# A change to a kernel

A Trainium2 kernel in raw Bass. Each change is traced through the code before it is run; then its result is given, and at the end why.

## The inputs

From the reference program:

~~~python
kernel_name = 'mk_early_fusion_embed_d1_tok_img256_r4_73974f'
~~~

The reference program's inputs, by name, type and shape:

~~~text
x: float32 [64, 64, 64, 3]
x_txt: int32 [64, 77]
L0_tok_fc0_w: float32 [3, 32]
L0_tok_fc0_b: float32 [32]
L0_tok_ln0_g: float32 [32]
L0_tok_ln0_b: float32 [32]
L0_tok_w1r: float32 [4, 32, 32, 12, 12]
L0_tok_w1i: float32 [4, 32, 32, 12, 12]
L0_tok_w2r: float32 [4, 32, 32, 12, 12]
L0_tok_w2i: float32 [4, 32, 32, 12, 12]
L0_tok_conv_w: float32 [4, 32, 32]
L0_tok_conv_b: float32 [4, 32]
L0_tok_ln_g: float32 [4, 32]
L0_tok_ln_b: float32 [4, 32]
L0_tok_fc1_w: float32 [32, 128]
L0_tok_fc1_b: float32 [128]
L0_tok_fc2_w: float32 [128, 64]
L0_tok_fc2_b: float32 [64]
L0_tok_fc3_w: float32 [64, 1]
L0_tok_fc3_b: float32 [1]
L0_txt_token_emb: float32 [8000, 64]
L0_txt_instr_emb: float32 [1024, 64]
L0_txt_arg_emb: float32 [1024, 64]
L0_txt_gamma: float32 [64]
L0_txt_beta: float32 [64]
L0_attn_W_qkv: float32 [192, 64]
L0_attn_W_proj: float32 [64, 64]
L0_attn_b_proj: float32 [64]
L0_attn_temperature: float32 [1]
L0_ffn_route_id: int32 [64]
L0_ffn_Wi: float32 [128, 64]
L0_ffn_bi: float32 [128]
L0_ffn_Wr: float32 [2, 16, 128, 128]
L0_ffn_br: float32 [2, 16, 128]
L0_ffn_Ws: float32 [2, 1, 128, 128]
L0_ffn_bs: float32 [2, 1, 128]
L0_ffn_Wo: float32 [64, 128]
L0_ffn_bo: float32 [64]
~~~

## The kernel

This version passes the check below. Parts that the changes do not touch are left out, as marked.

~~~python
import numpy as np
import concourse.bass as bass
from concourse import mybir
from contextlib import ExitStack, nullcontext
F32 = mybir.dt.float32
I32 = mybir.dt.int32
ALU = mybir.AluOpType
ACT = mybir.ActivationFunctionType
AX = mybir.AxisListType
IMGS, Y, X, C = 64, 64, 64, 32
PAIRS = IMGS // 2
KX, KYH = 12, 12
KY = 2 * KYH
MODES = KYH * KX
LAYERS = 4
CH = C // 2
STEM = 0
COUPLES = PAIRS // 2
TRIG = 2 * KX
EPS = 1e-5
TXT = 77
TOK = Y + TXT
TH = (TXT + 1) // 2
GATHERS = 8
XCH = 4
WCH = MODES // COUPLES
ROWBUFS = 6
def at_least(eng, sem, value):
    if isinstance(value, int) and value <= 0:
        return
    eng.wait_ge(sem, value)
def waits_apart(eng, passed):
    eng.sem_inc(passed, 1)
# ... lines 34 to 44 left out
def behind(i, p, j, lag, per):
    n, j = divmod(per * p + j - lag, per)
    i, p = i + n // 2, n % 2
    if isinstance(i, int) and not 0 <= i < COUPLES:
        return None
    return i, p, j
def token_network(nc, t, tokens):
    with ExitStack() as ctx:
        def sb(name, shape, dt=F32):
            return ctx.enter_context(nc.sbuf_tensor(name, shape, dt))
        def sem(name):
            return ctx.enter_context(nc.semaphore(name))
        h_dram = nc.dram_tensor("h_scratch", [PAIRS, 128, 16 * 128], F32).ap()
        g_dram = nc.dram_tensor("g_scratch", [KY, 2, IMGS, 2, 6 * CH * 2], F32).ap()
# ... lines 59 to 67 left out
        sq = [sb(f"sq{u}", [128, C + 1, 16]) for u in range(2)]
# ... lines 69 to 73 left out
        sums, root, inv, step = ([sb(f"{n}{h}", [128, 2, 16]) for h in range(2)] for n in ("sums", "root", "inv", "step"))
# ... lines 75 to 78 left out
        xin = [sb(f"xin{p}", [128, 2, 128]) for p in range(2)]
        spare = [tile[:].rearrange("p u c v r -> p (u c v r)") for tile in hp]
        by_pixel = lambda n: spare[1][:, 256 * n:256 * n + 256].rearrange("p (u k v r) -> p u k v r", u=2, k=XCH, v=2)
        xp, hx = [by_pixel(p) for p in range(2)], [by_pixel(2 + p) for p in range(2)]
        hxT = [spare[1][0:48, 1024 + 512 * h:1536 + 512 * h] for h in range(2)]
        asx = spare[0][:, 0:2 * KX * XCH * 2].rearrange("p (x k s) -> p x k s", k=XCH, s=2)
# ... lines 85 to 92 left out
        gbx = sb("gbx", [128, LAYERS, 2, C])
        dyi = sb("dyi", [128, 2, 32])
        ex = sb("ex", [128, 128])
        sgn = sb("sgn", [128, 1])
        side = sb("side", [128, 1])
        cw = sb("cw", [128, LAYERS, 2 * C])
        cwm = sb("cwm", [128, LAYERS, 2])
# ... lines 100 to 107 stand in the diff
        stem_gb = sb("stem_gb", [128, 4])
        fc1 = sb("fc1", [128, 128])
        fc1b = sb("fc1b", [128, 1])
        fc2 = sb("fc2", [128, 64])
        fc2b = sb("fc2b", [128, 1])
# ... lines 113 to 120 left out
        PAD = 64
        add = [a1[:, b, 0:PAD + TXT] for b in range(2)]
# ... lines 123 to 125 left out
        by_row = lambda flat: flat.rearrange("p (a n) -> p a n", n=64)
        a2_rows = [by_row(tile[:].rearrange("p u n -> p (u n)")) for tile in a2]
        rows1 = [(slice(0, C), by_row(a1[:].rearrange("p y n -> p (y n)"))), (slice(C, TH), a2_rows[0][:, 0:TH - C])]
        rows2 = [(slice(0, 9), a2_rows[0][:, 7:16]), (slice(9, 25), a2_rows[1]), (slice(25, TH), more)]
        ps = ctx.enter_context(nc.psum_tensor("ps", [128, 8, 512], F32))
# ... lines 131 to 137 stand in the diff
        a_ps = ps[:, 7, 0:8 * TRIG * 2]
        hx_ps, ax_ps, xk_ps = ps[0:48, 4, :], ps[:, 7, 0:XCH * TRIG * 2], ps[:, 7, 256:256 + MODES]
        xs_ps = ps[:, 5:7, 0:MODES]
        f1_ps, f2_ps, f3_ps = ps[:, 4:8, :], ps[:, 4:6, :], ps[:, 3, :]
        const_in = sem("const_in")
        late_in = sem("late_in")
        xin_ones = sem("xin_ones")
        small_step = sem("small_step")
        passed = sem("passed")
        zeroed = sem("zeroed")
        consts_ready = sem("consts_ready")
        xin_in = [sem(f"xin_in{p}") for p in range(2)]
        w_in = sem("w_in")
        w_mean = sem("w_mean")
        w_sub = sem("w_sub")
# ... lines 153 to 158 stand in the diff
        newton = sem("newton")
        dc_ready = sem("dc_ready")
        rstd_ready = sem("rstd_ready")
        norm_ready = sem("norm_ready")
        gain_ready = sem("gain_ready")
# ... lines 164 to 167 left out
        xp_in = [sem(f"xp_in{p}") for p in range(2)]
        hx_psr = sem("hx_psr")
# ... lines 170 to 172 left out
        a_psr = sem("a_psr")
# ... lines 174 to 195 left out
        txt_in = sem("txt_in")
        scan = sem("scan")
        idx_ready = sem("idx_ready")
        gathered = sem("gathered")
        tnorm = sem("tnorm")
# ... lines 201 to 211 stand in the diff
        def rank(s, g):
            return s * PAIRS + g
        def where(i, p, h, lag):
            c = behind(i, p, h, lag, 2)
            return c and (2 * c[0] + c[1], c[2])
# ... lines 217 to 220 left out
        def load_rows(eng, b, g, c):
            src = g_dram[:, c, bass.ds(2 * g, 2)].rearrange("k m b n -> k (m b n)")
            eng.dma_start(gin[64 * c:64 * c + KY].rearrange("k m s a c -> k (m s a c)"), src).then_inc(gt_in[b], 16)
            for n in range(2):
                eng.dma_start(gin[64 * c + 32:64 * c + 32 + KY, :, n].rearrange("k m a c -> k m (a c)"),
                              src.rearrange("k (m s n) -> k m s n", m=4, s=2)[:, :, 1 - n]).then_inc(gt_in[b], 16)
# ... lines 227 to 244 left out
        def _(sp):
            for dst, src in loads:
                sp.dma_start(dst[:], src[:]).then_inc(const_in, 16)
# ... lines 248 to 252 left out
            def load_xp(i, p):
                sp.dma_start(xp[p][:, :, 0:XCH - 1].rearrange("p u k v r -> p u (k v r)"), t["xp"][bass.ds(2 * i + p, 1)]
                             .rearrange("a p u n -> (a p) u n")).then_inc(xp_in[p], 16)
# ... lines 256 to 259 left out
            for dst, src in late_loads:
                sp.dma_start(dst[:], src[:]).then_inc(late_in, 16)
            for dst, name in ((state[:], "state"), (pos, "pos"), (txt_gb[:], "txt_gb")):
                sp.dma_start(dst, t[name]).then_inc(txt_in, 16)
            sp.wait_ge(zeroed, 1)
            def load_w(s, i):
                if not (isinstance(i, int) and i == 0 and isinstance(s, int) and s == 0):
# ... lines 267 to 279 left out
            def stem_step(i, p, h):
                g = 2 * i + p
                if behind(i, p, h, 0, 2):
                    if p == 0 and h == 0:
                        load_w(0, i)
                    if h == 1 and (nxt := behind(i, p, 0, -4, 2)):
                        sp.wait_ge(main_ready, 2 * rank(0, g) + 2)
# ... lines 287 to 293 stand in the diff
                    store_h(0, *c)
            each_step(sp, stem_step, 2, 2)
            def load_both(b, g):
                for c in range(2):
# ... lines 298 to 312 left out
            def layer_pass(s):
                between(s, False)
                def step(i, p, h):
# ... lines 316 to 318 left out
                    if nxt := where(i, p, h, -2):
                        sp.wait_ge(main_ready, 2 * rank(s, g) + h + 1)
# ... lines 321 to 331 left out
            def last_pass(s):
                between(s, True)
                def step(i, p, h):
                    g = 2 * i + p
                    if behind(i, p, h, 0, 2) and (nxt := where(i, p, h, -4)):
# ... lines 337 to 340 left out
                        sp.wait_ge(main_ready, 2 * rank(s, g) + h + 1)
# ... lines 342 to 356 left out
                    if isinstance(i, int) and i == COUPLES - 1 and p == 0 and h == 0:
# ... lines 358 to 361 left out
            with sp.Fori(1, LAYERS) as s:
                layer_pass(s)
            last_pass(LAYERS)
# ... lines 365 to 368 left out
        def _(pe):
            pe.wait_ge(const_in, NCONST)
            pe.wait_ge(consts_ready, CONSTS)
            def keep_awake(bank, columns, count):
                for _ in range(count):
                    if columns > 128:
                        moving = ident[:].unsqueeze(1).to_broadcast([128, columns // 128, 128])
                    else:
                        moving = ident[:, 0:columns]
# ... lines 378 to 391 stand in the diff
                if h == 0:
                    if is_last(s):
                        pe.wait_ge(zl_ready, 8 * g + 8)
                    else:
                        for c in range(2):
                            pe.wait_ge(zb_ready[c], rank(s, g) - PAIRS + 1)
                for u in range(2):
                    k = slice(64 * u, 64 * u + 2 * TRIG)
                    nc.tensor.matmul(main_ps(s, h, u), ex[k], zb[b][k, h, :],
                                     start=True, stop=False, skip_group_check=True, tile_position=(64 * u, 0))
            def conv(s, b, g, h):
                if is_last(s):
                    pe.wait_ge(h_in[b][h], 16 * ((LAYERS - 1) * PAIRS * (1 - b) + (g - b) // 2 + 1) if isinstance(g, int)
# ... lines 405 to 407 left out
                if isinstance(g, int) and g == 0 and h == 0:
                    pe.wait_ge(cw_ready, s)
                waits_apart(pe, passed)
                for r in range(8):
                    for u in range(2):
                        for m in range(2):
                            k = slice(64 * u, 64 * u + 64)
                            last = nc.tensor.matmul(main_ps(s, h, u)[64 * m:64 * m + 64, r:512:8],
                                                    hc[b][k, 8 * h + r, 64 * m:64 * m + 64], cwl[k],
                                                    start=False, stop=True, skip_group_check=True,
                                                    tile_position=(64 * u, 64 * m))
                last.then_inc(main_ready, 1)
# ... lines 420 to 427 left out
            def i1(s, g, first, end):
                if first == 0:
                    pe.wait_ge(gt_ready, rank(s, g) - PAIRS + 1)
                    pe.wait_ge(x_ready, PAIRS * s if isinstance(g, int) and g < 3 else rank(s, g) - 2)
# ... lines 432 to 436 left out
            def i1_last(b, g, h, e):
                if h == 0 and e == 0:
                    pe.wait_ge(gt_ready, rank(LAYERS, g) - PAIRS + 1)
# ... lines 440 to 445 left out
            def turn(s, b, g, h, k):
# ... lines 447 to 449 left out
                for a in range(4):
                    src = hp[b][:, :, :, :, 8 * h + 4 * k + a].rearrange("p u c v -> p (u c v)")
                    last = nc.tensor.transpose(t_mid[:, 128 * a:128 * a + 128], src, ident[:])
                last.then_inc(t_ready, 1)
            def turn_last(g, h, k):
                n = 4 * rank(LAYERS, g) + 2 * h
                pe.wait_ge(norm_ready, n + 2)
                pe.wait_ge(hc_ready, n + k)
                for a in range(4):
                    src = zt[h][:].rearrange("p u (n r) -> p (u n) r", r=8)[:, :, 2 * a + k]
                    last = nc.tensor.transpose(t_last[:, 128 * a:128 * a + 128], src, ident[:])
                last.then_inc(t_ready, 1)
            def f1(s, b, g, j):
# ... lines 463 to 465 left out
                for k in range(8):
                    for a in range(2):
                        for u in range(2):
                            row = 64 * a + 32 * u
                            last = nc.tensor.matmul(a_ps[row:row + 32, 2 * TRIG * k:2 * TRIG * k + 2 * TRIG],
                                                    hp[b][:, u, 8 * j + k].rearrange("p v r -> p (v r)"),
                                                    d1[:, a].rearrange("p x s -> p (x s)"),
                                                    start=True, stop=True, tile_position=(0, row))
                last.then_inc(a_psr, 1)
            def f2(s, b, g, m):
# ... lines 476 to 478 left out
                for a in range(6):
                    for c in range(2):
                        o = KY * (6 * m + a)
                        last = nc.tensor.matmul(x_ps[64 * c:64 * c + 64, o:o + KY],
                                                asb[b][:, KX * m + 2 * a + c].rearrange("y c s -> y (c s)"),
                                                cy[:], start=True, stop=True, tile_position=(0, 64 * c))
# ... lines 485 to 491 stand in the diff
                    last = nc.tensor.matmul(hx_ps[32 * q:32 * q + 16, 128 * a:128 * a + 128],
                                            hx[b].rearrange("p u k v r -> p (u k v) r")[:, :, 8 * h + r], ident[:],
                                            start=True, stop=True, tile_position=(0, 32 * q))
                last.then_inc(hx_psr, 1)
            def channels_out(g, h):
                pe.wait_ge(hx_ready, 2 * g + h + 1)
                at_least(pe, hc_ready, 4 * g + 2 * h)
                for q in range(2):
                    k = slice(32 * q, 32 * q + 16)
# ... lines 501 to 507 stand in the diff
                        for u in range(2):
                            row = 64 * a + 32 * u
                            last = nc.tensor.matmul(ax_ps[row:row + 32, 2 * TRIG * k:2 * TRIG * k + 2 * TRIG],
                                                    hx[b][:, u, k].rearrange("p v r -> p (v r)"),
                                                    d1[:, a].rearrange("p x s -> p (x s)"),
                                                    start=True, stop=True, tile_position=(0, row))
                last.then_inc(a_psr, 1)
            def f2_x(g):
                pe.wait_ge(a_ready, g + 1)
                for a in range(6):
                    for m in range(2):
                        for c in range(2):
                            row = 64 * m + 32 * c
                            last = nc.tensor.matmul(xk_ps[row:row + 2 * XCH, KY * a:KY * a + KY],
                                                    asx[:, KX * m + 2 * a + c].rearrange("y k s -> y (k s)"),
                                                    cy[:], start=True, stop=True, tile_position=(0, row))
                last.then_inc(xk_psr, 1)
            def modes_out(g):
                pe.wait_ge(xk_ready, g + 1)
                at_least(pe, x_ready, g)
                for m in range(2):
                    k = slice(64 * m, 64 * m + 32 + 2 * XCH)
                    last = nc.tensor.matmul(xs_ps[:, m, :], f0x[k, 1, :], xk[k], start=True, stop=True, tile_position=(64 * m, 0))
                last.then_inc(x_psr, 1)
            def stem():
# ... lines 533 to 550 left out
                pe.sem_inc(a_psr, 3 * PAIRS)
# ... lines 552 to 635 left out
            def fc1_rows(g, h, k):
                n = 4 * g + 2 * h + k
                pe.wait_ge(hc_ready, 4 * PAIRS * LAYERS + n + 1)
# ... lines 639 to 701 left out
        def _(act):
            act.wait_ge(const_in, NCONST)
            act.wait_ge(consts_ready, CONSTS)
            def square(s, g, h, u):
                q = 2 * rank(s, g) + h
                act.wait_ge(main_ready, q + 1)
                at_least(act, var_ready, 2 * q + u - 1)
                if is_last(s):
                    dst = sql[u][:, :, 0:C, :].rearrange("p v c r -> p v (c r)")
                else:
                    dst = sq[u][:, 0:C, :].rearrange("p (v c) n -> p v (c n)", v=2)
                nc.scalar.activation(dst, main_ps(s, h, u).rearrange("p (v n) -> p v n", v=2), ACT.Square
                                     ).then_inc(sq_ready, 1)
            def gelu(s, g, h, u):
                if u == 0 and h == 0:
                    act.wait_ge(a_psr, 4 * rank(s, g))
# ... lines 718 to 722 left out
            def hc_copy(s, g, h, k):
# ... lines 724 to 726 left out
                dst = ho[h][:, 4 * k:4 * k + 4].rearrange("p a n -> p (a n)")
                if s is STEM:
                    nc.scalar.activation(dst, ps[:, 2 + k, :], ACT.Identity, bias=stem_gb[:, 1:2], scale=stem_gb[:, 0:1]
                                         ).then_inc(hc_ready, 1)
# ... lines 731 to 737 stand in the diff
                nc.scalar.activation(ho[h][:, 4 * k:4 * k + 4].rearrange("p a n -> p (a n)"), t_last, ACT.Identity,
                                     bias=lnp[:, 1:2], scale=lnp[:, 0:1]).then_inc(hc_ready, 1)
            def a_copy(s, b, g, j):
                act.wait_ge(a_psr, 4 * rank(s, g) + j + 1)
# ... lines 742 to 747 left out
            def x_copy(s, g):
                act.wait_ge(x_psr, rank(s, g) + 1)
                dst = xsb[:, :, bass.ds(2 * g, 2)]
                if s is STEM:
                    nc.scalar.activation(dst, xs_ps.rearrange("p m k -> p k m"), ACT.Copy, scale=stem_gb[:, 2:3]).then_inc(x_ready, 1)
                else:
                    nc.scalar.copy(dst, x_ps.rearrange("p (m k) -> p k m", m=2)).then_inc(x_ready, 1)
            def coefficients(s, g, n):
                if n == 0:
                    act.wait_ge(gt_in[0], 96 * (rank(s, g) - PAIRS + 1))
                dst, src = gt[0][:, :, :, n, :], gin[:, :, n].rearrange("k m a c -> k c m a")
                if n == 0:
                    nc.scalar.copy(dst, src)
                else:
                    nc.scalar.activation(dst, src, ACT.Copy, scale=side[:]).then_inc(gt_ready, 1)
            def hx_copy(g, h):
                act.wait_ge(hx_psr, 2 * g + h + 1)
                at_least(act, t_ready, 4 * g + 2 * h - 2)
                nc.scalar.copy(hxT[h], hx_ps).then_inc(hx_ready, 1)
            def ax_copy(g):
                act.wait_ge(a_psr, g + 1)
                at_least(act, xk_psr, g)
                nc.scalar.copy(asx.rearrange("p x k s -> p k x s"), ax_ps.rearrange("p (k x s) -> p k x s", k=XCH, s=2)
                               ).then_inc(a_ready, 1)
            def xk_copy(g):
                act.wait_ge(xk_psr, g + 1)
                at_least(act, x_psr, g)
                nc.scalar.copy(xk, xk_ps).then_inc(xk_ready, 1)
# ... lines 776 to 784 stand in the diff
                        stem_root(g, h)
                    if out:
                        hc_copy(STEM, *out, 1)
                    if h == 1 and (c := where(i, p, h, 2)):
                        ax_copy(c[0])
                    if c := where(i, p, h, 2):
                        hx_copy(*c)
                    if h == 0 and (c := where(i, p, h, 3)):
                        xk_copy(c[0])
                    if h == 1 and (c := where(i, p, h, 4)):
# ... lines 795 to 800 stand in the diff
                    if here:
                        square(s, here[0], 0, 0)
                    if older:
                        hc_copy(s, older[0], 1, 1)
                    if here:
                        square(s, here[0], 0, 1)
# ... lines 807 to 837 left out
            def mix(s):
                for e in range(KY // 2):
                    stored(act, s, e)
                    act.wait_ge(mix_ready, KY // 2 * (s - 1) + e + 1)
                    nc.scalar.copy(gs[e % ROWBUFS][:, :, 1], by_group(ps[:, 2 * (e % 4) + 1, 0:KX * C])).then_inc(gs_ready[1], 1)
# ... lines 843 to 847 left out
            def conv_weights(s):
                act.wait_ge(main_ready, 2 * PAIRS * s)
                nc.scalar.copy(cwl[:], cw[:, bass.ds(s - 1, 1)].rearrange("p a n -> p (a n)")).then_inc(cw_ready, 1)
# ... lines 851 to 874 left out
            act.sem_inc(hp_ready, 4 * PAIRS)
# ... lines 876 to 885 left out
            for h in range(2):
                act.wait_ge(h_out[h], 16 * PAIRS * LAYERS)
            last_pass(LAYERS)
        @block.vector
        def _(dve):
            def text_rows():
# ... lines 892 to 909 left out
                for half in range(2):
                    k, r, w = TH * half, slice(64 * half, 64 * half + 64), TH if half == 0 else TXT - TH
                    for m, src in enumerate((state[r, k:k + w], add[b][r, PAD + k:PAD + k + w], args[r, k:k + w])):
                        v.tensor_copy(idx[r, m, 0:w], src).then_inc(idx_ready, 1)
# ... lines 914 to 921 left out
            def text_sum():
                v, wide, link = nc.vector, [128, TH, 64], chained(0)
                dve.wait_ge(gathered, 16 * 3 * TH)
                for rows in (rows1, rows2):
                    link(*[v.tensor_tensor(emb[:, piece], emb[:, piece], tile, ALU.add) for piece, tile in rows])
                link(v.tensor_reduce(tstat[:], emb[:], axis=AX.X, op=ALU.add))
                link(v.tensor_scalar(tstat[:], tstat[:], 1.0 / 64, None, ALU.mult))
                link(v.tensor_tensor(emb[:], emb[:], tstat[:].unsqueeze(2).to_broadcast(wide), ALU.subtract))
            def text_squares():
                v, link = nc.vector, chained(TNORM - 8)
                link(*[v.tensor_tensor(tile, emb[:, piece], emb[:, piece], ALU.mult) for piece, tile in rows1])
                link(*[v.tensor_reduce(tstat[:, piece], tile, axis=AX.X, op=ALU.add) for piece, tile in rows1])
                link(v.tensor_scalar(tstat[:], tstat[:], 1.0 / 64, EPS, ALU.mult, ALU.add))
            def text_end(n):
                v, wide = nc.vector, [128, TH, 64]
                if n == 0:
                    dve.wait_ge(trstd_ready, 1)
                    v.tensor_tensor(emb[:], emb[:], tstat[:].unsqueeze(2).to_broadcast(wide), ALU.mult).then_inc(tnorm, 1)
                if n == 1:
                    dve.wait_ge(tnorm, TNORM - 2)
                    v.tensor_tensor(emb[:], emb[:], txt_gb[:, 0:1, :].to_broadcast(wide), ALU.mult).then_inc(tnorm, 1)
                if n == 2:
                    dve.wait_ge(tnorm, TNORM - 1)
                    v.tensor_tensor(emb[:], emb[:], txt_gb[:, 1:2, :].to_broadcast(wide), ALU.add).then_inc(tnorm, 1)
            for p in range(2):
                nc.vector.memset(xin[p][:], 1.0).then_inc(xin_ones, 1)
            dve.wait_ge(const_in, NCONST)
# ... lines 949 to 955 stand in the diff
                dve.wait_ge(small_step, 2 * n + 1)
                nc.vector.tensor_scalar(mean, mean, 1.0 / C, None, ALU.mult).then_inc(small_step, 1)
# ... lines 958 to 963 stand in the diff
            for u in range(2):
                nc.vector.memset(sq[u][:, C:C + 1, :], C * EPS).then_inc(consts_ready, 1)
                nc.vector.memset(sql[u][:, :, C:C + 1, :], C * EPS).then_inc(consts_ready, 1)
            nc.vector.tensor_scalar(stem_gb[:, 3:4], stem_gb[:, 3:4], float(Y * X), None, ALU.mult).then_inc(consts_ready, 1)
            for gain in (gbx[:, :, 0, :], lnp[:, 0:1], stem_gb[:, 0:1], stem_gb[:, 2:3]):
                nc.vector.tensor_scalar(gain, gain, float(np.sqrt(C)), None, ALU.mult).then_inc(consts_ready, 1)
            nc.vector.memset(ps[:, 4:8, :], 0.0).then_inc(consts_ready, 1)
            dve.wait_ge(consts_ready, CONSTS - 1)
            nc.vector.tensor_scalar(cb[:], cb[:], float(Y * X), None, ALU.mult).then_inc(consts_ready, 1)
            dve.wait_ge(consts_ready, CONSTS)
# ... lines 974 to 984 stand in the diff
                else:
                    dst, src = var[u][:], sq[u][:].rearrange("p c n -> p n c")
                nc.vector.tensor_reduce(dst, src, axis=AX.X, op=ALU.add).then_inc(var_ready, 1)
            def normalise(s, g, h, u):
                n = 4 * rank(s, g) + 2 * h + u
                dve.wait_ge(rstd_ready, n + 1)
                if is_last(s):
                    dve.wait_ge(t_ready, 2 * (2 * rank(s, g) + h) - 2)
                    by_px = lambda tile: tile.rearrange("p (v c r) -> p v c r", v=2, c=C)
                    scale = rstd[u][:].rearrange("p (v r) -> p v r", v=2).unsqueeze(2).to_broadcast([128, 2, C, 8])
                else:
                    at_least(dve, hp_ready, n - 3)
# ... lines 997 to 1002 stand in the diff
                dve.wait_ge(root_ready, q + 1)
                v.reciprocal(inv[h][:], root[h][:]).then_inc(newton, 1)
                dve.wait_ge(newton, 4 * q + 1)
                v.tensor_tensor(step[h][:], inv[h][:], inv[h][:], ALU.mult).then_inc(newton, 1)
                dve.wait_ge(newton, 4 * q + 2)
# ... lines 1008 to 1025 stand in the diff
                z = zt[h][:, u].rearrange("p (c n) -> p c n", c=C)
                dve.wait_ge(norm_ready, 4 * rank(s, g) + 2 * h + u + 1)
                nc.vector.tensor_tensor(z, z, channels(s, 0).unsqueeze(2).to_broadcast([128, C, 16]), ALU.mult
                                        ).then_inc(gain_ready, 1)
            def bias(s, g, h, u):
                z = zt[h][:, u].rearrange("p (c n) -> p c n", c=C)
                dve.wait_ge(gain_ready, 4 * rank(s, g) + 2 * h + u + 1)
                nc.vector.tensor_tensor(z, z, channels(s, 1).unsqueeze(2).to_broadcast([128, C, 16]), ALU.add
# ... lines 1034 to 1044 left out
            def coefficients(b, g):
                dve.wait_ge(gt_in[b], 48 * (g - b) + 96 + 96 * (LAYERS - 1) * PAIRS * (1 - b))
                for n in range(2):
                    dst, src = gt[b][:, :, :, n, :], gin[:, :, n].rearrange("k m a c -> k c m a")
                    if n == 0:
                        nc.vector.tensor_copy(dst, src)
                    else:
                        nc.vector.tensor_scalar(dst, src, side[:], None, ALU.mult).then_inc(gt_ready, 1)
            def w_sum(s, i):
                dve.wait_ge(w_in, 16 * (COUPLES * s + i + 1))
                if not (isinstance(i, int) and i == 0 and s is STEM):
                    dve.wait_ge(w_cent, COUPLES * s + i)
                nc.vector.tensor_reduce(wmean[:], wsb[:, bass.ds(i * WCH, WCH)],
# ... lines 1058 to 1073 stand in the diff
                    couple(step, i, 2)
                text_rows()
# ... lines 1076 to 1081 stand in the diff
                    if old:
                        normalise(s, *old, 0)
                        gain(s, *old, 0)
                        bias(s, *old, 0)
                    if here:
                        reduce(s, *here, 0)
# ... lines 1088 to 1091 left out
                    if here:
                        reduce(s, *here, 1)
                def odd(i, p):
# ... lines 1095 to 1099 left out
                    if here:
                        reduce(s, *here, 0)
# ... lines 1102 to 1137 left out
            def out_copy(g, h, b):
# ... lines 1139 to 1141 left out
                nc.vector.tensor_scalar(hst[b][:, 512 * h:512 * h + 512], f3_ps, fc3b[:], None, ALU.add).then_inc(hst_ready, 1)
# ... lines 1143 to 1156 left out
            nc.vector.tensor_scalar(xsb[:, 0, :], xsb[:, 0, :], stem_gb[:, 3:4], None, ALU.add).then_inc(dc_ready, 1)
            dve.sem_inc(gain_ready, 4 * PAIRS)
# ... lines 1159 to 1173 left out
        def _(pool):
            nc.gpsimd.memset(gin[:], 0.0).then_inc(zeroed, 1)
            pool.wait_ge(const_in, NCONST)
            pool.wait_ge(consts_ready, CONSTS)
            def rstds(s, g, h, u):
                pool.wait_ge(var_ready, 4 * rank(s, g) + 2 * h + u + 1)
                nc.gpsimd.tensor_tensor(rstd[u][:], var[u][:], mhalf[:], ALU.pow).then_inc(rstd_ready, 1)
            def w_centre(s, i):
# ... lines 1182 to 1187 left out
                nc.gpsimd.tensor_scalar(wmean[:], wmean[:], 1.0 / C, None, ALU.mult).then_inc(w_sub, 1)
# ... lines 1189 to 1193 left out
                nc.gpsimd.tensor_tensor(chunk[:, :, 0, :], chunk[:, :, 0, :], sgn[:].unsqueeze(2).to_broadcast([128, WCH, C]),
                                        ALU.mult).then_inc(w_cent, 1)
# ... lines 1196 to 1210 left out
            def gather(first, count):
                for k, c in [divmod(n, TH) for n in range(first, first + count)]:
                    dst = emb[:, c, :] if k == 0 else [tile[:, c - at.start, :] for at, tile in (rows1, rows2)[k - 1]
                                                       if at.start <= c < at.stop][0]
                    nc.gpsimd.indirect_dma_start(
                        out=dst, out_offset=None, in_=t[("token_emb", "instr_emb", "arg_emb")[k]],
                        in_offset=bass.IndirectOffsetOnAxis(ap=idx[:, k, c:c + 1], axis=0)).then_inc(gathered, 16)
            stem()
            pool.sem_inc(rstd_ready, 4 * PAIRS)
# ... lines 1220 to 1227 left out
HEADS, HD = 8, 8
# ... lines 1229 to 1231 left out
def attention_and_experts(nc, t, tokens, out):
    with ExitStack() as ctx:
        def sb(name, shape, dt=F32):
            return ctx.enter_context(nc.sbuf_tensor(name, shape, dt))
        def sem(name):
            return ctx.enter_context(nc.semaphore(name))
# ... lines 1238 to 1284 left out
        ps = ctx.enter_context(nc.psum_tensor("pst", [128, 8, 512], F32))
# ... lines 1286 to 1338 left out
        loads = [(ident, "ident"), (wk, "wk"), (wq, "wq"), (wv, "wv"), (hmask, "hmask"), (temp, "temp"), (mask, "mask")]
# ... lines 1340 to 1347 left out
        def _(sp):
            for dst, name in loads:
                sp.dma_start(dst[:], t[name]).then_inc(t_const, 16)
# ... lines 1351 to 1357 left out
            for dst, name in expert_loads:
                sp.dma_start(dst[:], t[name]).then_inc(t_experts, 16)
# ... lines 1360 to 1380 left out
        def _(pe):
            pe.wait_ge(t_const, 16 * len(loads))
# ... lines 1383 to 1441 left out
            def back_o(i, p):
                g = num(i, p)
                pe.wait_ge(osb_ready, g + 1)
                pe.wait_ge(q_ready, min(g + 3, PAIRS) if isinstance(g, int) else g + 3)
# ... lines 1446 to 1517 left out
        def _(act):
            act.wait_ge(t_zero, 4)
            act.wait_ge(t_const, 16 * len(loads))
# ... lines 1521 to 1593 left out
        def _(dve):
# ... lines 1595 to 1605 left out
            dve.wait_ge(t_const, 16 * len(loads))
            nc.vector.tensor_scalar(hmask[:], hmask[:], temp[:], None, ALU.mult).then_inc(t_setup, 1)
            def norm(x, n, sq, st, mu, va, chain, base, va_ready, g, free):
                wide = [128, 3, 64]
                nc.vector.tensor_reduce(st[:], x[:], axis=AX.X, op=ALU.add).then_inc(chain, 1)
                dve.wait_ge(chain, base + 4 * g + 1)
                nc.vector.tensor_scalar(mu[:], st[:], 1.0 / 64, None, ALU.mult).then_inc(chain, 1)
                dve.wait_ge(chain, base + 4 * g + 2)
                free()
                nc.vector.tensor_tensor(n[:], x[:], mu[:].unsqueeze(2).to_broadcast(wide), ALU.subtract).then_inc(chain, 1)
                dve.wait_ge(chain, base + 4 * g + 3)
                nc.vector.tensor_tensor(sq[:], n[:], n[:], ALU.mult).then_inc(chain, 1)
                dve.wait_ge(chain, base + 4 * g + 4)
                nc.vector.tensor_reduce(va[:], sq[:], axis=AX.X, op=ALU.add).then_inc(va_ready, 1)
            def norm_end(n, rs, rs_ready, n_ready, g):
                dve.wait_ge(rs_ready, 2 * g + 2)
                nc.vector.tensor_tensor(n[:], n[:], rs[:].unsqueeze(2).to_broadcast([128, 3, 64]), ALU.mult).then_inc(n_ready, 1)
# ... lines 1623 to 1629 left out
            def with_mask(i, p, b):
# ... lines 1631 to 1634 left out
                nc.vector.tensor_tensor(tile[:].rearrange("p (a h) k -> p a h k", a=2),
                                        s_ps.rearrange("p a (h k) -> p a h k", h=4),
                                        mask[:, b, :].unsqueeze(1).unsqueeze(1).to_broadcast([128, 2, 4, KEYS]),
                                        ALU.add).then_inc(sm_ready, 1)
            def row_max(i, p, b):
# ... lines 1640 to 1643 left out
                nc.vector.tensor_reduce(mx[n][:], sm[n][:], axis=AX.X, op=ALU.max).then_inc(mx_ready, 1)
            def o_norm(i, p):
                g = num(i, p)
                dve.wait_ge(o_psr, 3 * g + 3)
                sums = o_ps.rearrange("p (c d) -> p c d", d=HD + 1)
                nc.vector.reciprocal(rden[:], sums[:, :, HD]).then_inc(rden_ready, 1)
                dve.wait_ge(rden_ready, g + 1)
                at_least(dve, oT_psr, g)
                nc.vector.tensor_tensor(osb[:].rearrange("p b (h d) -> p (b h) d", h=HEADS),
                                        sums[:, :, 0:HD], rden[:].unsqueeze(2).to_broadcast([128, 3 * HEADS, HD]),
                                        ALU.mult).then_inc(osb_ready, 1)
# ... lines 1655 to 1709 left out
        def _(pool):
            pool.wait_ge(t_setup, 6)
            def power(va, rs, va_ready, rs_ready, i, p):
# ... lines 1713 to 1715 left out
                nc.gpsimd.tensor_scalar(va[:], va[:], 1.0 / 64, EPS, ALU.mult, ALU.add).then_inc(rs_ready, 1)
                pool.wait_ge(rs_ready, 2 * g + 1)
                nc.gpsimd.tensor_tensor(rs[:], va[:], mh[:], ALU.pow).then_inc(rs_ready, 1)
            def keys(i, p, m):
# ... lines 1720 to 1723 left out
                wide = [128, HEADS // 2, TOK]
                nc.gpsimd.tensor_tensor(km[p][:, m], kT[:, m:m + 1, :].to_broadcast(wide), hmask[:].unsqueeze(2).to_broadcast(wide),
                                        ALU.mult).then_inc(km_ready, 1)
# ... lines 1727 to 1756 left out
def layouts(inp):
    f = lambda k: np.asarray(inp[k])
    out = {}
    x = f("x").reshape(PAIRS, 2, 2, 8, 2, 2, X, 3)
    out["x"] = x.transpose(0, 4, 3, 5, 7, 2, 1, 6).reshape(PAIRS, 2, 48, 2, 128)
    out["xp"] = x.transpose(0, 1, 6, 4, 7, 5, 2, 3).reshape(PAIRS, 128, 2, 96)
    wr, wi = (np.concatenate([f("L0_tok_w1" + a), f("L0_tok_w2" + a)], axis=3)
              .reshape(LAYERS, C, C, KY, 6, 2).transpose(0, 5, 1, 4, 3, 2) for a in "ri")
    w = np.empty((LAYERS, 2, C, 2, 6, KY, 2, C), np.float32)
    w[:, :, :, 0, ..., 0, :], w[:, :, :, 0, ..., 1, :] = wr, wi
# ... lines 1767 to 1783 stand in the diff
            for b in range(2):
                for n in range(2):
                    f0x[32 * n + 8 * a + 2 * k + b, 0, a, :, b] = f4[k]
                    f0x[64 * n + 32 * a + 2 * k + b, 1, a, :, b] = f4[k]
    out["fc0x"] = f0x.reshape(128, 2, 4 * C)
    out["conv_b"] = np.tile(f("L0_tok_conv_b")[None], (64, 1, 1))
    g = np.concatenate([f("L0_tok_ln0_g")[None], f("L0_tok_ln_g")])
    b = np.concatenate([f("L0_tok_ln0_b")[None], f("L0_tok_ln_b")])
    out["lnp"] = np.tile(np.stack([g[-1], b[-1]], axis=-1), (4, 1))
    sg, sb_ = g[0], b[0]
    zero = np.zeros(64)
    out["stem_gb"] = np.stack([np.tile(np.repeat(sg, 2), 2), np.tile(np.repeat(sb_, 2), 2), np.tile(np.repeat(sg, 2), 2),
                               np.concatenate([np.stack([sb_, zero[0:C]], axis=1).reshape(64), zero])], axis=1)
    out["gbx"] = np.tile(np.stack([g, b], axis=1)[None, 0:LAYERS], (128, 1, 1, 1))
# ... lines 1798 to 1801 left out
    fc3 = np.zeros((2, 64, 32), np.float32)
    for y in range(2):
        fc3[y, :, y] = f("L0_tok_fc3_w")[:, 0]
    out["fc3_w"] = fc3.reshape(128, 32)
# ... lines 1806 to 1869 left out
~~~

## The check

Each version is built for the chip and then run in the instruction-level simulator with its race detector on. The run must end, and the outputs must be finite and agree with the reference within bounds. A version can fail by a data race, a semaphore race, a deadlock, NaN or inf, wrong values, a read of memory that it has not written, or a refusal by the build. The simulator fills memory that was never written with NaN and refuses most reads of bytes that still belong to an earlier tile.

## Change 1, to the kernel above

~~~diff
--- before.py
+++ after.py
@@ -100,8 +100,13 @@
         cwl = sb("cwl", [128, 2 * C])
         cb = sb("cb", [64, LAYERS, C])
         cbm = sb("cbm", [64, LAYERS])
-        f0 = sb("f0", [128, C, 16])
-        f0m = sb("f0m", [128, 16])
+        wgram = sb("wgram", [128, 1 + XCH, C])
+        wgm = sb("wgm", [128, 1 + XCH])
+        gprod = sb("gprod", [128, XCH, C])
+        gram = sb("gram", [128, XCH])
+        pick = sb("pick", [128, XCH + 32])
+        quad = sb("quad", [128, 2, XCH, 16])
+        prod = [sb(f"prod{h}", [128, 2, XCH, 16]) for h in range(2)]
         f0x = sb("f0x", [128, 2, 4 * C])
         f0xm = sb("f0xm", [128, 4, 2])
         lnp = sb("lnp", [128, 2])
@@ -131,7 +136,9 @@
         def is_last(s):
             return isinstance(s, int) and s == LAYERS
         def main_ps(s, h, u):
-            return ps[:, u if isinstance(s, int) and s in (STEM, LAYERS) else 2 * h + u, :]
+            return ps[:, u if is_last(s) else 2 * h + u, :]
+        def quad_ps(h):
+            return ps[:, h, 0:128]
         t_mid, t_last = ps[:, 4, :], ps[:, 2, :]
         z_mid, z_last = [ps[:, 5 + c, :] for c in range(2)], [ps[:, 6 + c, 0:128] for c in range(2)]
         x_ps = ps[:, 6, 0:2 * MODES]
@@ -153,6 +160,8 @@
         w_cent = sem("w_cent")
         cw_ready = sem("cw_ready")
         main_ready = sem("main_ready")
+        prod_ready = sem("prod_ready")
+        quad_sum = sem("quad_sum")
         sq_ready = sem("sq_ready")
         var_ready = sem("var_ready")
         root_ready = sem("root_ready")
@@ -201,11 +210,11 @@
         trstd_ready = sem("trstd_ready")
         txt_out = sem("txt_out")
         block = ctx.enter_context(nc.Block())
-        loads = [(f0, t["fc0"]), (f0x, t["fc0x"]), (cb, t["conv_b"]), (cw, t["conv_w"]), (gbx, t["gbx"]), (lnp, t["lnp"]), (stem_gb, t["stem_gb"]),
+        loads = [(wgram, t["fc0g"]), (pick, t["pick"]), (f0x, t["fc0x"]), (cb, t["conv_b"]), (cw, t["conv_w"]), (gbx, t["gbx"]), (lnp, t["lnp"]), (stem_gb, t["stem_gb"]),
                  (ident, t["ident"]), (d1, t["d1"]), (cy, t["cy"])]
         late_loads = [(dyi, t["dyi"]), (ex, t["ex"]), (sgn, t["sgn"]), (side, t["side"]), (fc1, t["fc1_w"]), (fc1b, t["fc1_b"]),
                       (fc2, t["fc2_w"]), (fc2b, t["fc2_b"]), (fc3, t["fc3_w"]), (fc3b, t["fc3_b"])]
-        CONSTS = 19
+        CONSTS = 20
         TNORM = 16
         NCONST = 16 * len(loads)
         NLATE = 16 * len(late_loads)
@@ -287,7 +296,7 @@
                         waits_apart(sp, passed)
                         load_x(nxt[0], nxt[1])
                 if h == 0 and not (isinstance(i, int) and g == 0) and behind(i, p, h, 0, 2) and (nxt := behind(i, p, h, -2, 2)):
-                    sp.wait_ge(norm_ready, 4 * g)
+                    sp.wait_ge(norm_ready, 2 * g)
                     waits_apart(sp, passed)
                     load_xp(nxt[0], nxt[1])
                 if c := where(i, p, h, 3):
@@ -378,14 +387,11 @@
                     nc.tensor.matmul(bank[:, 0:columns], ident[:], moving, start=True, stop=True)
             def widen_stem(p, i, h):
                 q = 2 * (2 * i + p) + h
-                at_least(pe, sq_ready, 2 * q)
+                at_least(pe, prod_ready, q - 1)
                 if h == 0:
                     pe.wait_ge(xin_in[p], 32 * (i + 1))
-                for u in range(2):
-                    k = slice(64 * u, 64 * u + 64)
-                    last = nc.tensor.matmul(main_ps(STEM, h, u), xin[p][k, h, :], f0[k].rearrange("k c n -> k (c n)"),
-                                            start=True, stop=True, tile_position=(64 * u, 0))
-                last.then_inc(main_ready, 1)
+                nc.tensor.matmul(quad_ps(h), xin[p][:, h, :], quad[:].rearrange("k u a n -> k (u a n)"), start=True, stop=True
+                                 ).then_inc(main_ready, 1)
             def widen(s, b, g, h):
                 q = 2 * rank(s, g) + h
                 pe.wait_ge(norm_ready, 2 * q if is_last(s) else 2 * q - 2)
@@ -485,7 +491,7 @@
                 if m == 1:
                     last.then_inc(x_psr, 1)
             def turn_x(b, g, h):
-                pe.wait_ge(norm_ready, 4 * g + 2 * h + 2)
+                pe.wait_ge(norm_ready, 2 * g + h + 1)
                 at_least(pe, hx_ready, 2 * g + h)
                 for r in range(8):
                     q, a = divmod(r, 4)
@@ -501,7 +507,7 @@
                     nc.tensor.matmul(ps[:, 2 + q, :], f0x[k, 0, :], hxT[h][k], start=True, stop=True, tile_position=(32 * q, 0)
                                      ).then_inc(t_ready, 1)
             def f1_x(b, g):
-                pe.wait_ge(norm_ready, 4 * g + 4)
+                pe.wait_ge(norm_ready, 2 * g + 2)
                 at_least(pe, xk_ready, g)
                 for k in range(XCH):
                     for a in range(2):
@@ -731,7 +737,7 @@
                 else:
                     nc.scalar.copy(dst, t_mid).then_inc(hc_ready, 1)
             def stem_root(g, h):
-                act.wait_ge(var_ready, 4 * g + 2 * h + 2)
+                act.wait_ge(var_ready, 2 * g + h + 1)
                 nc.scalar.activation(root[h][:], sums[h][:], ACT.Sqrt).then_inc(root_ready, 1)
             def affine(g, h, k):
                 act.wait_ge(t_ready, 4 * rank(LAYERS, g) + 2 * h + k + 1)
@@ -776,9 +782,6 @@
             def stem():
                 def step(i, p, h):
                     g, out = 2 * i + p, where(i, p, h, 3)
-                    if behind(i, p, h, 0, 2):
-                        square(STEM, g, h, 0)
-                        square(STEM, g, h, 1)
                     if out:
                         hc_copy(STEM, *out, 0)
                     if behind(i, p, h, 0, 2):
@@ -795,6 +798,7 @@
                         x_copy(STEM, c[0])
                 each_step(act, step, 2, 2)
                 act.sem_inc(a_ready, 3 * PAIRS)
+                act.sem_inc(sq_ready, 4 * PAIRS)
             def layer(s):
                 def even(i, p):
                     here, old, older, nxt = (where(i, p, 0, lag) for lag in (0, 2, 4, -2))
@@ -949,7 +953,7 @@
             small = [(cb[:], cbm[:], [64, LAYERS, C]),
                      (cw[:, 0:LAYERS - 1].rearrange("p l (c v) -> p l v c", v=2), cwm[:, 0:LAYERS - 1], [128, LAYERS - 1, 2, C]),
                      (cw[:, LAYERS - 1].rearrange("p (v c) -> p v c", v=2), cwm[:, LAYERS - 1], [128, 2, C]),
-                     (f0[:].rearrange("p c n -> p n c"), f0m[:], [128, 16, C]),
+                     (wgram[:], wgm[:], [128, 1 + XCH, C]),
                      (f0x[:].rearrange("p w (a c b) -> p (w a) b c", a=2, b=2), f0xm[:], [128, 4, 2, C])]
             for n, (tile, mean, shape) in enumerate(small):
                 nc.vector.tensor_reduce(mean, tile, axis=AX.X, op=ALU.add).then_inc(small_step, 1)
@@ -958,6 +962,19 @@
                 dve.wait_ge(small_step, 2 * n + 2)
                 nc.vector.tensor_tensor(tile, tile, mean.unsqueeze(len(shape) - 1).to_broadcast(shape), ALU.subtract
                                         ).then_inc(consts_ready, 1)
+            dve.wait_ge(consts_ready, len(small))
+            steps = 2 * len(small)
+            nc.vector.tensor_tensor(gprod[:], wgram[:, 1:1 + XCH], wgram[:, 0:1].to_broadcast([128, XCH, C]), ALU.mult
+                                    ).then_inc(small_step, 1)
+            dve.wait_ge(small_step, steps + 1)
+            nc.vector.tensor_reduce(gram[:], gprod[:], axis=AX.X, op=ALU.add).then_inc(small_step, 1)
+            dve.wait_ge(small_step, steps + 2)
+            nc.vector.tensor_tensor(gram[:], gram[:], pick[:, 32:32 + XCH], ALU.add).then_inc(small_step, 1)
+            dve.wait_ge(small_step, steps + 3)
+            wide = [128, 2, XCH, 16]
+            nc.vector.tensor_tensor(quad[:], gram[:].unsqueeze(1).unsqueeze(3).to_broadcast(wide),
+                                    pick[:, 0:32].rearrange("p (u n) -> p u n", u=2).unsqueeze(2).to_broadcast(wide), ALU.mult
+                                    ).then_inc(consts_ready, 1)
             nc.vector.memset(mhalf[:], -0.5).then_inc(consts_ready, 1)
             for p in range(2):
                 nc.vector.memset(xp[p][:, :, XCH - 1], 1.0).then_inc(consts_ready, 1)
@@ -974,11 +991,6 @@
             def reduce(s, g, h, u):
                 n = 4 * rank(s, g) + 2 * h + u
                 dve.wait_ge(sq_ready, n + 1)
-                if s is STEM:
-                    at_least(dve, root_ready, 2 * g + h - 1)
-                    dst, src = sums[h][:, u], sq[u][:].rearrange("p c n -> p n c")
-                    nc.vector.tensor_reduce(dst, src, axis=AX.X, op=ALU.add).then_inc(var_ready, 1)
-                    return
                 at_least(dve, rstd_ready, n - 1)
                 if is_last(s):
                     dst, src = var[u][:].rearrange("p (v r) -> p v r", v=2), sql[u][:].rearrange("p v c r -> p v r c")
@@ -997,6 +1009,23 @@
                     by_px = lambda tile: tile.rearrange("p (c n) -> p c n", c=C)
                     scale = rstd[u][:].unsqueeze(1).to_broadcast([128, C, 16])
                 nc.vector.tensor_tensor(by_px(zt[h][:, u]), by_px(main_ps(s, h, u)), scale, ALU.mult).then_inc(norm_ready, 1)
+            def by_input(tile, h):
+                return tile.rearrange("p u k v r -> p u (k v) r")[:, :, :, 8 * h:8 * h + 8]
+            def quad_form(i, p, h):
+                g = 2 * i + p
+                q = 2 * g + h
+                if h == 0:
+                    dve.wait_ge(xp_in[p], 16 * (i + 1))
+                dve.wait_ge(main_ready, q + 1)
+                nc.vector.tensor_tensor(prod[h][:].rearrange("p u k (v r) -> p u (k v) r", v=2),
+                                        quad_ps(h).rearrange("p (u k r) -> p u k r", u=2, r=8), by_input(xp[p], h), ALU.mult
+                                        ).then_inc(prod_ready, 1)
+                dve.wait_ge(prod_ready, q + 1)
+                at_least(dve, root_ready, q - 1)
+                nc.vector.tensor_reduce(sums[h][:], prod[h][:].rearrange("p u k n -> p u n k"), axis=AX.X, op=ALU.add
+                                        ).then_inc(quad_sum, 1)
+                dve.wait_ge(quad_sum, q + 1)
+                nc.vector.tensor_scalar(sums[h][:], sums[h][:], C * EPS, None, ALU.max).then_inc(var_ready, 1)
             def stem_scale(g, h):
                 q = 2 * g + h
                 v = nc.vector
@@ -1008,18 +1037,18 @@
                 v.scalar_tensor_tensor(step[h][:], step[h][:], -0.5, sums[h][:], ALU.mult, ALU.mult).then_inc(newton, 1)
                 dve.wait_ge(newton, 4 * q + 3)
                 v.scalar_tensor_tensor(inv[h][:], step[h][:], 1.5, inv[h][:], ALU.add, ALU.mult).then_inc(newton, 1)
-            def stem_normalise(i, p, h, u):
+            def stem_normalise(i, p, h):
                 g = 2 * i + p
-                if u == 0:
-                    dve.wait_ge(newton, 4 * (2 * g + h) + 4)
-                    if h == 0:
-                        dve.wait_ge(xp_in[p], 16 * (i + 1))
-                        at_least(dve, a_psr, g - 1)
-                        at_least(dve, hx_psr, 2 * (g - 1))
-                part = (slice(None), u, slice(None), slice(None), slice(8 * h, 8 * h + 8))
-                nc.vector.tensor_tensor(hx[p][part], xp[p][part],
-                                        inv[h][:, u].rearrange("p (v r) -> p v r", v=2).unsqueeze(1).to_broadcast([128, XCH, 2, 8]),
-                                        ALU.mult).then_inc(norm_ready, 1)
+                dve.wait_ge(newton, 4 * (2 * g + h) + 4)
+                if h == 0:
+                    at_least(dve, a_psr, g - 1)
+                    at_least(dve, hx_psr, 2 * (g - 1))
+                for u in range(2):
+                    part = (slice(None), u, slice(None), slice(None), slice(8 * h, 8 * h + 8))
+                    last = nc.vector.tensor_tensor(hx[p][part], xp[p][part],
+                                                   inv[h][:, u].rearrange("p (v r) -> p v r", v=2).unsqueeze(1)
+                                                   .to_broadcast([128, XCH, 2, 8]), ALU.mult)
+                last.then_inc(norm_ready, 1)
             def channels(s, which):
                 return gbx[:, bass.ds(s, 1), which, :].rearrange("p a c -> p (a c)")
             def gain(s, g, h, u):
@@ -1058,16 +1087,14 @@
                                         axis=AX.X, op=ALU.add).then_inc(w_mean, 1)
             def stem():
                 def step(i, p, h):
-                    g, old = 2 * i + p, behind(i, p, h, 1, 2)
+                    old = behind(i, p, h, 1, 2)
                     here = behind(i, p, h, 0, 2)
                     if old:
                         o = 2 * old[0] + old[1]
                         stem_scale(o, old[2])
-                        for u in range(2):
-                            stem_normalise(old[0], old[1], old[2], u)
+                        stem_normalise(*old)
                     if here:
-                        for u in range(2):
-                            reduce(STEM, g, h, u)
+                        quad_form(i, p, h)
                     if p == 0 and h == 1 and here:
                         w_sum(STEM, i)
                 for i in range(2):
@@ -1076,6 +1103,8 @@
                 with dve.Fori(2, COUPLES) as i:
                     couple(step, i, 2)
                 couple(step, COUPLES, 2, 3)
+                dve.sem_inc(var_ready, 2 * PAIRS)
+                dve.sem_inc(norm_ready, 2 * PAIRS)
             def layer(s):
                 def even(i, p):
                     here, old = where(i, p, 0, 0), where(i, p, 0, 1)
@@ -1767,17 +1796,24 @@
     w[:, :, :, 1, ..., 0, :], w[:, :, :, 1, ..., 1, :] = wi, wr
     out["w"] = w.reshape(LAYERS, 128, MODES, 2, C)
     cw = np.zeros((2, C, 2, LAYERS, C, 2), np.float32)
-    fc0 = np.zeros((2, 64, C, 2, 8), np.float32)
+    fc0g = np.zeros((2, 64, 1 + XCH, C), np.float32)
+    pick = np.zeros((2, 64, XCH + 32), np.float32)
     for v in range(2):
         cw[:, :, v, :, :, v] = f("L0_tok_conv_w").transpose(2, 0, 1)
         for r in range(8):
-            fc0[:, 6 * r + 3 * v:6 * r + 3 * v + 3, :, v, r] = f("L0_tok_fc0_w")
-    fc0[:, 48] = f("L0_tok_fc0_b")[:, None, None]
+            fc0g[:, 6 * r + 3 * v:6 * r + 3 * v + 3, 0] = f("L0_tok_fc0_w")
+            for u in range(2):
+                pick[u, 6 * r + 3 * v:6 * r + 3 * v + 3, 16 * u + 8 * v + r] = 1
+    fc0g[:, 48, 0] = f("L0_tok_fc0_b")
+    pick[0, 48, 0:16] = pick[1, 48, 16:32] = 1
+    pick[:, 48, 32 + XCH - 1] = C * EPS
     cw = cw.reshape(128, LAYERS, C, 2)
     out["conv_w"] = np.concatenate([cw[:, 0:LAYERS - 1], cw[:, LAYERS - 1:].transpose(0, 1, 3, 2).reshape(128, 1, C, 2)],
                                    axis=1).reshape(128, LAYERS, 2 * C)
-    out["fc0"] = fc0.reshape(128, C, 16)
     f4 = np.concatenate([f("L0_tok_fc0_w"), f("L0_tok_fc0_b")[None]])
+    fc0g[:, :, 1:] = f4
+    out["fc0g"] = fc0g.reshape(128, 1 + XCH, C)
+    out["pick"] = pick.reshape(128, XCH + 32)
     f0x = np.zeros((128, 2, 2, C, 2), np.float32)
     for k in range(XCH):
         for a in range(2):
~~~

### Trace

1. Hunks in order.
 - SBUF: `f0`, `f0m` go. `wgram`, `wgm`, `gprod`, `gram`, `pick`, `quad` and `prod[0..1]` come.
 - `main_ps` loses its stem case; `quad_ps(h)` is bank h, columns 0:128.
 - Semaphores `prod_ready` and `quad_sum` are new. `loads` has one more entry, and `CONSTS` is 20.
 - SP: the `load_xp` gate becomes `norm_ready` 2g.
 - PE: `widen_stem` is one K=128 matmul gated by `prod_ready`; `turn_x` and `f1_x` take new `norm_ready` counts.
 - ACT: `stem_root` waits for `var_ready` 2g+h+1. The stem squares go, and `act.sem_inc(sq_ready, 4 * PAIRS)` comes.
 - DVE: Gram setup, `quad_form`, one `norm_ready` increment per half, and two `dve.sem_inc` lines after the stem.
 - Host: `fc0g` and `pick` replace `fc0`.

2. Is the algebra right? `xin` partition 64u+6r+3v+c holds the input, and partition 64u+48 holds 1.0. The centred row `wgram[:,0]` times rows 1..4, summed over C, gives gram[k,a]. On the input rows `pick` is 1 only for the same u, v, r; on row 48 it is 1 for every v, r of the same u. The PSUM column order is (u,a,v,r), so it holds (G x)_a per pixel. Multiplying by `xp` channel a and summing over a gives the sum of squares. Rows 49..63 have a zero factor row and zero `pick`. C*EPS enters through row 48 with a=3, where `xp` channel 3 is the memset 1.0. The `ALU.max` keeps the root positive. The values agree with the old sum.

3. Shapes. `quad_ps(h)` splits 128 as u=2, k=8, r=8. `by_input` gives [128,2,8,8], because v has stride 16 and k has stride 32, so they merge. `prod` viewed as (k v) r has the same shape. The host order (yA,yB) makes r of `xp` equal to 8h+yB, and `xin` uses h=yA. One input is in PSUM and one in SBUF, and the output is in SBUF: legal. `quad` broadcasts to [128,2,4,16] from both sides. The matmul has 128 moving columns in one bank.

4. Constants. Five for `small`, one for `quad`, one for `mhalf`, two for `xp`, four for sq/sql, one for `stem_gb`, four for gains, one for PSUM, one for `cb`: 20. The last wait before `cb` is 19, which is met. `small_step` is 10 after the loop, then 11, 12 and 13, each waited by the next dependent instruction. `gprod` waits for `consts_ready` 5, so all centring has finished. PE waits for 20, so `quad` is written before it is read.

5. Can PE overwrite a bank being read? At q=0 and 1 there is no wait, and banks 0 and 1 are fresh. At q=2, `prod_ready` 1 means prod of q=0 has read bank 0. At q=63 the wait is 62, so q=61 has left bank 1. DVE may read the other bank meanwhile, and that is a different bank. Where the hidden stem lines put `keep_awake` is not printed.

6. `sums[h]` and `prod[h]`. At q, `root_ready` q-1 covers the root of q-2; the Newton steps of q-2 ran at step q-1 under `newton` waits. `prod[h]` of q-2 was consumed before `quad_sum` q-1, which DVE waited for. Reduce and max are separated by `quad_sum` q+1. `stem_root` at q=0 waits for 1, at q=63 for 64: one increment each.

7. `xp`. The moved read now comes first in `quad_form`, which has the wait `xp_in[p]` 16(i+1) for h=0; the normalise follows in the next step. SP at pair g waits for `norm_ready` 2g, meaning pair g-1 is complete, then overwrites that buffer with pair g+1. At g=1 the count is 2, at g=30 it is 60. DVE reaches 2g before it needs pair g+1, so no cycle closes.

8. Two `hx` writes with one increment on the second: DVE is a strict FIFO, so the second's completion covers the first. `turn_x` at g=31, h=1 waits for 64, and `f1_x` at 31 waits for 64. Both are right if only normalises have counted.

9. Totals. `sq_ready` has no stem increments now, and the 128 comes from ACT alone. `var_ready`: 64 plus 64; the 64th was already seen through `root_ready` before the last `stem_scale`. The first layer `widen` waits for `norm_ready` 126 and gets up to 128.

10. What stands before `dve.sem_inc(norm_ready, 2 * PAIRS)`? The tail is `couple(step, COUPLES, 2, 3)`. Its first step has old = (15,1,1): `stem_scale`, then `stem_normalise`, whose last `tensor_tensor` carries the 64th increment. `here` is None there, and the later tail steps have both None, so no printed DVE wait follows. Then come the two `sem_inc` lines. The body of `couple` is left out.

11. Is a bare `sem_inc` held until that `tensor_tensor` completes? The Trainium skill's PSUM page says a sequencer-only increment waits only for dispatch, not completion, of earlier engine instructions. So 63 + 64 = 127 can be reached while the last `hx` write is in flight. PE's `turn_x(1, 31, 1)` and `f1_x` waits for 64 are then met by the wrong increment, and PE reads `hx[1]` early.

12. Is the same form present elsewhere? `act.sem_inc(a_ready, 3 * PAIRS)` follows `x_copy(31)`, whose `x_psr` wait depends on `f2_x` having seen `a_ready` 32. `pe.sem_inc(a_psr, ...)` comes after `modes_out`'s `xk_ready` wait, if stem order is as the names suggest. Those are ordered; the new `norm_ready` one has no such wait.

13. SBUF: 2868 bytes added against 2112 removed, a small growth.

14. Weighing: arithmetic, counts, reuse and bank turns all close. The one opening is the `norm_ready` bulk increment, which the PE wait for 64 can take in place of the last normalise. The forecast is a semaphore race, with real doubt about whether the detector treats same-engine increments as ordered.

Verdict before the run: it fails with a semaphore race (chance of passing: 45 in 100).

### Result

The version failed with a semaphore race.

~~~text
SemaphoreRace: PE (I-1856) waits for semaphore $123 norm_ready >= 64, which can be met by DVE (I-7806) (incremented it to 64) and also by DVE (I-7808) (incremented it to 128): on hardware the wait may pass after either.
~~~

## Trying a fix

Step 11 found this fault. PE (I-1856) waits for norm_ready >= 64. DVE (I-7806) is the last stem_normalise, and DVE (I-7808) is the bare dve.sem_inc(norm_ready, 2 * PAIRS). A repair must order the second after completion of the first.

~~~diff
--- before.py
+++ after.py
@@ -1105,4 +1105,5 @@
                 couple(step, COUPLES, 2, 3)
                 dve.sem_inc(var_ready, 2 * PAIRS)
+                dve.wait_ge(norm_ready, 2 * PAIRS)
                 dve.sem_inc(norm_ready, 2 * PAIRS)
             def layer(s):
~~~

The stem makes 64 increments of norm_ready, so the new wait passes only when the last normalise has completed, and the bulk increment then follows everything PE's wait counts. It cannot deadlock on its own increment, since all 64 are issued earlier. The var_ready increment is already ordered through root_ready 64. The remaining risk is a second fault in the layers, which the failing run may have hidden. Chance of passing: 84 in 100.

The patched version passed the check.

The run confirms that one wait, `dve.wait_ge(norm_ready, 2 * PAIRS)`, clears the race and that no second fault showed in the simulator; the patched version was not run on a chip. The patch cures the fault and keeps the whole change. Ordering the bulk increment after the last normalise is not the only repair, as the try's "must" has it: ordering it after PE's waits for 64 would also be safe. The wait could also stand before `dve.sem_inc(var_ready, 2 * PAIRS)`, likewise after the tail `couple`. The body of `couple` is left out, but the message shows the order: DVE (I-7806) brings `norm_ready` to 64, and DVE (I-7808) then brings it to 128.

## Why change 1 failed

A wait must not be satisfiable by an increment that is ordered neither after the wait nor after the increments that the wait counts; here the check enforces it, and the mechanism is the dispatch rule of the Trainium skill's PSUM page that step 11 cites. Before the change each `tensor_tensor` of `stem_normalise` carried its own increment, 4·32 = 128 in all, so no bulk increment was needed. By that page's rule a chip could be harmed too: PE could read unfinished `hx[1]`.

The trace in hindsight. The forecast was right. Steps 10 and 11 decided it, and they hold. Recounted: `CONSTS` 20, first layer `widen` at 126, SBUF 2868 bytes against 2112, SP gates 2 and 60. Step 9's reason for clearing `var_ready` holds, since the last `stem_scale` waits for `root_ready` 64, which needs `var_ready` 64 first; the patched version passed with that bulk increment left as it was. Step 10 left the body of `couple` unseen, and step 12 inferred PE's stem order from names. The failing run settles step 14's doubt: the detector does not treat a bare `sem_inc` as ordered after the completion of an earlier `tensor_tensor` on the same engine that no wait or explicit drain covers.

To carry over. When a bulk `sem_inc` tops up a semaphore, check for each wait that is not meant to count it, but whose count it could help to fill, that the `sem_inc` is ordered, directly or through another engine, after the increments that the wait counts or after the wait itself. Issue order on the engine that made the last real increment is not enough.
